# A change to a kernel

A Trainium2 kernel in raw Bass. Each change is traced through the code before it is run; then its result is given, and at the end why.

## The inputs

From the reference program:

~~~python
kernel_name = 'mk_flamingo_gated_d1_seqx_r4_68bb3c'
~~~

The reference program's inputs, by name, type and shape:

~~~text
x: float32 [16, 112, 512]
ctx_512: float32 [16, 375, 128]
g_xattn: float32 [1]
g_ffn: float32 [1]
L0_xattn_Wq: float32 [2048, 512]
L0_xattn_w_kc_q: float32 [16, 128, 384]
L0_xattn_w_kc_kv: float32 [16, 128, 128]
L0_xattn_W_qr: float32 [16, 384, 64]
L0_xattn_W_kr: float32 [16, 128, 64]
L0_xattn_Wo: float32 [512, 2048]
L0_ffn_gate_w: float32 [64, 512]
L0_ffn_gu_w: float32 [64, 256, 512]
L0_ffn_dp_w: float32 [64, 512, 128]
L0_ffn_sh_gate_w: float32 [128, 512]
L0_ffn_sh_up_w: float32 [128, 512]
L0_ffn_sh_down_w: float32 [512, 128]
L0_ffn_sh_gate1_w: float32 [1, 512]
~~~

## The kernel

This version passes the check below. Parts that the changes do not touch are left out, as marked.

~~~python
from contextlib import ExitStack
import numpy as np
import concourse.bass as bass
from concourse import mybir
F32 = mybir.dt.float32
F32R = mybir.dt.float32r
I32 = mybir.dt.int32
U32 = mybir.dt.uint32
ALU = mybir.AluOpType
ACT = mybir.ActivationFunctionType
AX_X = mybir.AxisListType.X
B, S, C = 16, 112, 512
L, D = 375, 128
H, K, Q, R = 16, 128, 384, 64
E, I, TOP = 64, 128, 8
EPS = 1e-5
P = 128
CJ = C // P
QC = 3
QW = Q // QC
QH = Q // 2
PERM = np.concatenate([np.arange(QW), QH + np.arange(QW), np.arange(QW, QH), QH + np.arange(QW, QH)])
LJ, LP = 3, L // 3
GB = 4
NG = B // GB
GT = GB * S
ROWS = H * S
# ... lines 28 to 38 stand in the diff
def rope_tables(length, dim):
    inv = (1.0 / np.float32(10000.0) ** (np.arange(0, dim, 2, dtype=np.float32) / np.float32(dim))).astype(np.float32)
    f = (np.arange(length, dtype=np.float32)[:, None] * inv[None, :]).astype(np.float32)
    sin = np.repeat(np.sin(f), 2, axis=-1).astype(np.float32)
    cos = np.repeat(np.cos(f), 2, axis=-1).astype(np.float32)
    return sin, cos
def shape_constants():
    sq, cq = rope_tables(S, Q)
    sk, ck = rope_tables(L, D)
    sr = np.concatenate([-sq[:, :QH], sq[:, QH:]], axis=1)
    skn = np.concatenate([-sk[:, :D // 2], sk[:, D // 2:]], axis=1)
    cq, sr = cq[:, PERM], sr[:, PERM]
    sr[:, 2 * QW:] = np.concatenate([sr[:, -QW // 2:], sr[:, 2 * QW:-QW // 2]], axis=1)
    qt = lambda a: np.ascontiguousarray(a.T.reshape(QC, QW, S).transpose(1, 0, 2))
    lt = lambda a: np.ascontiguousarray(a.reshape(LJ, LP, D).transpose(1, 0, 2))
    tri = np.triu(np.ones((S, S), np.float32), 1)
    return {
        "c_cos_q": qt(cq), "c_sin_q": qt(sr), "c_cos_k": lt(ck), "c_sin_k": lt(skn),
        "c_ident": np.eye(P, dtype=np.float32),
        "c_before": tri,
        "c_ones": np.ones((S, P), np.float32),
# ... lines 60 to 62 left out
        "c_table": np.stack([np.tile(B * S + np.arange(SPAN, dtype=np.int32) % CAP, E).view(np.float32),
                             (YR + np.repeat(np.arange(E, dtype=np.int32), SPAN) * CAP
                              + np.tile(np.arange(SPAN, dtype=np.int32) % CAP, E)).astype(np.int32).view(np.float32),
# ... lines 66 to 71 left out
        "c_caps": np.asarray(CAPS, np.float32)[None, :],
        "c_caps_whole": np.asarray(CAPS, np.int32)[None, :],
        "c_pad_rows": np.zeros((CAP, C), np.float32),
    }
NQ = NG * H
CONTEXT_AT, FOLD_AT = 8, 2
NBK = -(-RT // 4)
TB = 4
TURN_LAG, ATTEND_LAG = 4, 2
ROPE_STEPS = ("cos", "sin left", "sin right", "add", "high", "low")
ROPE_AT = {5 + n: step for n, step in enumerate(ROPE_STEPS)}
ALL_LAGS = TURN_LAG + ATTEND_LAG + 1
HALF = GB // 2 * RT + ALL_LAGS
PASSES = [tuple(range(g * GB, (g + 1) * GB)) for g in range(NG - 1)] + [(B - 4, B - 3), (B - 2, B - 1)]
STEPS = ("norm", "turn", "router", "choose", "rank", "place", "scatter low", "scatter high")
STORE_LAG = 4
LEFT = (2, 2, 1, 0)
START = {2: (0, 12, 20, 28), 1: (0, 9, 18, 28)}
SCATTERS = {"scatter low": range(TOP // 2), "scatter high": range(TOP // 2, TOP),
            **{f"scatter {k}": range(k, k + 1) for k in range(TOP)}}
# ... lines 92 to 97 stand in the diff
def left_over(g):
    return [*range((g + 1) * GB - LEFT[g], (g + 1) * GB)]
def slots(g, i):
    at = START[LEFT[g]][i]
    whole = {"turn": at + 2, "router": at + 4, "choose": at + 5, "rank": at + 7, "place": at + 8,
             **{f"scatter {k}": at + 9 + k for k in range(TOP)}}
    return {"stats": max(0, at - 2), "norm": max(1, at - 1), **(whole if i < GB - LEFT[g] else {})}
def between(g, slot):
    if g == 0:
        return []
    return [(step, (g - 1) * GB + i) for i in range(GB) for step, at in slots(g - 1, i).items() if at == slot]
def beside(p, h):
    if p == 0 or p >= NG:
        return []
    at = ({"turn": 0, "router": 2, "rank": 6},) if LEFT[p - 1] == 1 else \
        ({"turn": 0, "router": 1, "rank": 3}, {"turn": 2, "router": 4, "rank": 7})
    return [(step, b) for b, heads in zip(left_over(p - 1), at) for step, head in heads.items() if head == h]
LATE = {HALF + 2 + n * 3 // 2: (STEPS[n % len(STEPS)], B - GB + n // len(STEPS)) for n in range(2 * len(STEPS))}
B1, B2 = B - 2, B - 1
END = [("stats", B1), ("keep", B2), ("norm", B1), ("stats", B2), ("norm", B2), ("turn", B1), ("router", B1), ("turn", B2),
       ("choose", B1), ("rank", B1), ("router", B2), ("place", B1), ("scatter low", B1), ("scatter high", B1),
# ... lines 119 to 124 stand in the diff
    g, t = n // (GB * RT), n % (GB * RT) + 2
    if g == NG - 1 and HALF <= t:
        if n % 2 and t - HALF in POOL_FREE:
            return "pool"
        return ("act", "dve")[n % 2]
    return "pool"
SCALED = {}
for _n in range(B * RT):
    SCALED[_n] = scaled_by(_n), sum(scaled_by(m) == scaled_by(_n) for m in range(_n + 1))
def route_banks(b):
    if b >= B1:
        return b - B1, 2 + b - B1, 4 + b - B1
    if b in left_over(b // GB):
        return (3, 6, 7) if LEFT[b // GB] == 1 else (0, 1 + b % 2, 3)
    return 7, 7 if b >= B - GB else 6, 7
def x_bank(b):
    return 4 + b if b < GB else 7
def block_end(blk):
    return min(TB * blk + TB - 1, RT - 1)
def attend_at(t):
# ... lines 145 to 149 left out
def rows_until(x):
    return sum(TILES[y][1] for y in range(x % NXE, x + 1, NXE))
def rows_put(x):
    return sum(TILES[y][1] for y in range(x % NY, x + 1, NY))
def build(nc, a, out):
    with ExitStack() as ctx:
# ... lines 156 to 159 left out
        bank = [ctx.enter_context(nc.psum_tensor(f"bank{i}", [P, 512], F32)) for i in range(8)]
# ... lines 161 to 164 left out
        xn2_dram = nc.dram_tensor("xn2_dram", [B * S + CAP, C], F32).ap()
        table = nc.dram_tensor("table", [E * SPAN, 3], F32).ap()
        parts = nc.dram_tensor("parts", [YR + E * CAP, C], F32).ap()
# ... lines 168 to 173 left out
        before = kept("before", [S, S])
# ... lines 175 to 196 left out
        token_w = kept("token_w", [P, CJ, E + 1 + 2 * I])
        shared_out = kept("shared_out", [I, C])
# ... lines 199 to 208 left out
        wq_s = [[sb(f"wq_s{i}{p}", [P, CJ, K], F32R) for p in "hl"] for i in range(2)]
        wcq_s = [[sb(f"wcq_s{i}{p}", [K, Q], F32R) for p in "hl"] for i in range(2)]
        wkv = [sb(f"wkv{i}", [K, D]) for i in range(NO)]
        v_w = [[sb(f"v_w{i}{p}", [D, C], F32R) for p in "hl"] for i in range(2)]
        with ExitStack() as wo_ctx:
            wo = [wo_ctx.enter_context(nc.sbuf_tensor(f"wo{i}", [K, C], F32)) for i in range(NO)]
        v_w += [[sb(f"v_w{i}{p}", [D, C], F32R) for p in "hl"] for i in range(2, NV)]
        xn_t = [sb(f"xn_t{p}", [P, CJ, GB, S], F32R) for p in "hl"]
# ... lines 217 to 220 left out
        kv_r = [[sb(f"kv_r{i}{p}", [LP, LJ, D], F32R) for p in "hl"] for i in range(2)]
        kv_t = [[sb(f"kv_t{i}{p}", [D, L + 1], F32R) for p in "hl"] for i in range(2)]
# ... lines 223 to 239 left out
        with ExitStack() as turn_ctx:
            def turn_sb(name, shape, dt=F32):
                return turn_ctx.enter_context(nc.sbuf_tensor(name, shape, dt))
            q_hk = [[turn_sb(f"q_hk{i}{p}", [K, GT], F32R) for p in "hl"] for i in range(2)]
            q_rope = [turn_sb(f"q_rope{i}", [QW, QC, GT]) for i in range(2)]
            q_sin = turn_sb("q_sin", [QW, QC, GT])
            w_m = [turn_sb(f"w_m{i}", [R, Q + D]) for i in range(NF)]
        prob = [sb(f"prob{i}", [P, L]) for i in range(NP)]
        prob_t = [[sb(f"prob_t{i}{p}", [LP, LJ, TB * P], F32R) for p in "hl"] for i in range(2)]
        q_t = [sb(f"q_t{p}", [D, GB, H, S], F32R) for p in "hl"]
        def q_rows(part, b, at, width):
            return q_t[part][:, b % GB, :, :].rearrange("d h s -> d (h s)")[:, at:at + width]
        att_ctx.close()
        with ExitStack() as expert_ctx:
            def expert_sb(name, shape, dt=F32):
                return expert_ctx.enter_context(nc.sbuf_tensor(name, shape, dt))
            w_gu = [expert_sb(f"w_gu{i}", [P, CJ, 2 * I]) for i in range(NE)]
            w_dp = [expert_sb(f"w_dp{i}", [I, C]) for i in range(NE)]
            w_gu_s = [[expert_sb(f"w_gu_s{i}{p}", [P, CJ, 2 * I], F32R) for p in "hl"] for i in range(2)]
            w_dp_s = [[expert_sb(f"w_dp_s{i}{p}", [I, C], F32R) for p in "hl"] for i in range(3)]
            xg_t = [[expert_sb(f"xg_t{i}{p}", [P, CJ * CAP], F32R) for p in "hl"] for i in range(2)]
# ... lines 261 to 267 stand in the diff
        sh_t = [kept(f"sh_t{i}", [P, I]) for i in range(2)]
        sh_v = [kept(f"sh_v{i}", [P, I]) for i in range(2)]
        sh_w = [kept(f"sh_w{i}", [P, I]) for i in range(2)]
        sh_wt = [kept(f"sh_wt{i}", [I, P]) for i in range(2)]
        x_g = [kept(f"x_g{i}", [P, 3, C]) for i in range(NXE)]
        y_sb = [[kept(f"y_sb{i}{t}", [P, C]) for t in range(3)] for i in range(NY)]
        t_rows = [kept(f"t_rows{i}", [P, 3, 3]) for i in range(NROW)]
        base_all = kept("base_all", [P, CT, C])
        base_in = [base_all[:, i, :] for i in range(CT)]
        xs_all = kept("xs_all", [P, CT, C])
        xs = [xs_all[:, i, :] for i in range(CT)]
        l_entry = kept("l_entry", [TR, 3])
        l_xt = kept("l_xt", [P, CJ, TR])
        s_first, s_const, s_late, s_zero = sem("s_first"), sem("s_const"), sem("s_late"), sem("s_zero")
        s_const_k = sem("s_const_k")
        s_tanh, s_pad = sem("s_tanh"), sem("s_pad")
        s_wm_ld = [sem(f"s_wm_ld{i}") for i in range(NF)]
        s_m, s_m_copy, s_m_st = sem("s_m"), sem("s_m_copy"), [sem(f"s_m_st{i}") for i in range(NW)]
        s_wo = [sem(f"s_wo{i}") for i in range(NO)]
        s_vf, s_v_st = sem("s_vf"), [sem(f"s_v_st{i}") for i in range(2)]
# ... lines 288 to 316 left out
        s_ws_a, s_ws_v = sem("s_ws_a"), sem("s_ws_v")
        s_xg = [sem(f"s_xg{i}") for i in range(NXE)]
        s_et, s_et_a, s_et_v = sem("s_et"), sem("s_et_a"), sem("s_et_v")
        s_gate = sem("s_gate")
        s_gu, s_tanh_e, s_inner, s_down = sem("s_gu"), sem("s_tanh_e"), sem("s_inner"), sem("s_down")
        s_y = sem("s_y")
        s_put = [sem(f"s_put{i}") for i in range(NY)]
        lp = {n: sem(f"s_loop_{n}") for n in ("load", "gather", "turn", "turned", "gu", "tanh", "half",
                                              "inner", "down", "y", "stored")}
# ... lines 326 to 337 left out
        def wait_rows_put(eng):
            for x in range(E - NY, E):
                eng.wait_ge(s_put[x % NY], 16 * rows_put(x))
# ... lines 341 to 343 left out
        def behind_loop(eng, body):
            eng.wait_ge(s_rounds, 6)
            n = eng.value_load(rounds[0:1, 0:1], min_val=0, max_val=-(-(B * S - min(CAPS)) // TR))
# ... lines 347 to 351 left out
        def sync(sp):
# ... lines 353 to 524 left out
            def load_expert(x):
                e = sp.value_load(order[0:1, x:x + 1], min_val=0, max_val=E - 1)
                if x >= NE:
                    sp.wait_ge(s_ws_v, 2 * (x - NE + 1))
# ... lines 529 to 532 left out
            def load_rows(x):
                e = sp.value_load(order[0:1, x:x + 1], min_val=0, max_val=E - 1)
                size, n = TILES[x]
                if x >= NROW:
                    sp.wait_ge(s_put[(x - NROW) % NY], 16 * rows_put(x - NROW))
                sp.dma_start(t_rows[x % NROW][0:size, 0:n, :], table.rearrange("(e m) w -> e m w", m=SPAN)
                             [bass.ds(e, 1), 0:size * n, :].rearrange("one (p t) w -> p (one t) w", t=n))\
# ... lines 540 to 559 left out
            def body(eng, r, x):
                e = eng.value_load(order[0:1, bass.ds(x, 1)], min_val=0, max_val=E - 1)
                cap = eng.value_load(caps_whole[0:1, bass.ds(x, 1)], min_val=min(CAPS), max_val=CAP)
# ... lines 563 to 566 left out
                eng.dma_start(l_entry[:], table[bass.ds(e * SPAN + cap + r * TR, TR), :]).then_inc(lp["load"], 16)
# ... lines 568 to 584 left out
        def tensor(pe):
            def products(out_ap, weights, moving, first, last):
                (wh, wl), (mh, ml) = weights, moving
                pe.matmul(out_ap, wh, mh, start=first, stop=False)
                pe.matmul(out_ap, wh, ml, start=False, stop=False)
                return pe.matmul(out_ap, wl, mh, start=False, stop=last)
# ... lines 591 to 602 left out
            def turn_context(b):
# ... lines 604 to 610 left out
                elif b == B - GB + 1:
                    pe.wait_ge(s_route, NR * (B - GB - LEFT[NG - 2]))
                elif b == B - 1:
# ... lines 614 to 619 left out
            def project(g, h):
# ... lines 621 to 634 left out
                for j in range(CJ):
                    m = products(bank[0][:, 0:GT], [w[:, j, :] for w in wq_s[n % 2]],
                                 [x[:, j, :, :].rearrange("p b s -> p (b s)") for x in xn_t], j == 0, j == CJ - 1)
                m.then_inc(s_qp, 1)
            def latent(g, h):
# ... lines 640 to 649 left out
                for c in range(QC):
# ... lines 651 to 653 left out
                    products(bank[1 + m % 4][0:QW, 0:GT], [w[:, c * QW:(c + 1) * QW] for w in wcq_s[n % 2]],
# ... lines 655 to 683 left out
            def score_tile(g, b, t):
# ... lines 685 to 691 left out
                products(bank[n % 3][:, 0:L + 1], [q_rows(p, b, t * P, P) for p in range(2)],
                         [k[:] for k in kv_t[b % 2]], True, True).then_inc(s_score, 1)
            def turn_tile(b, t):
                n = b * RT + t
                bk = 3 + n % 2
# ... lines 697 to 703 left out
                for j in range(LJ):
                    m = pe.transpose(bank[bk][0:LP, j * P:(j + 1) * P], prob[n % NP][:, j * LP:(j + 1) * LP], ident[:])
                m.then_inc(s_pt, 1)
            def attend(g, b, blk):
                n, width = b * NBK + blk, min(TB, RT - TB * blk) * P
                bk = 5 + n % 2
# ... lines 710 to 719 left out
                for j in range(LJ):
                    m = products(bank[bk][:, 0:width], [k[:, j, :] for k in kv_r[b % 2]],
                                 [p[:, j, 0:width] for p in prob_t[n % 2]], j == 0, j == LJ - 1)
                m.then_inc(s_ctx, 1)
            def project_out(p):
# ... lines 725 to 730 left out
                elif p == NG - 1:
# ... lines 732 to 734 left out
                for h in range(H):
# ... lines 736 to 739 left out
                    for b in batches:
                        m = products(bank[4 + b % GB][0:S, :], [q[:, b % GB, h, :] for q in q_t],
                                     [v[:] for v in v_w[n % NV]], h == 0, h == H - 1)
                    m.then_inc(s_o, 1)
            def finish(step, b):
                turned, logits, ranks = route_banks(b)
                if step == "turn":
# ... lines 747 to 749 left out
                    elif b == B - GB:
                        pe.wait_ge(s_kt_lo, B - 1)
                        pe.wait_ge(s_route, NR * b)
                    elif b in left_over(b // GB):
                        pe.wait_ge(s_x2t, b)
                    elif b < B - GB:
                        pe.wait_ge(s_route, NR * (b - 1) + R_RANKED)
                    elif b < B1:
# ... lines 758 to 817 left out
                        attend(g, g * GB + b, blk)
                    if t < GB * RT:
                        b, i = g * GB + t // RT, t % RT
                        if i == 7 and b + GB < B:
                            turn_x(b + GB)
                        if i == 11 and b + 1 < B:
                            turn_context(b + 1)
                project_out(g if g < NG - 1 else NG)
            for step, b in END:
                finish(step, b)
            def turn(x):
                size, tiles = TILES[x]
                pe.wait_ge(s_xg[x % NXE], 16 * rows_until(x))
                for t in range(tiles):
                    n = FIRST[x] + t
                    if n >= 3:
                        pe.wait_ge(s_et_v, n - 2)
                    for j in range(CJ):
                        m = pe.transpose(bank[n % 3][:, j * size:(j + 1) * size], x_g[x % NXE][0:size, t, j * P:(j + 1) * P],
                                         ident[0:size, 0:size])
# ... lines 838 to 868 stand in the diff
                    m = eng.transpose(bank[0][:, j * TR:(j + 1) * TR], x_g[0][0:TR, 0, j * P:(j + 1) * P], ident[0:TR, 0:TR])
                m.then_inc(lp["turn"], 1)
                take(eng, "turned")
                for bk, at in ((2, 0), (3, I)):
                    for j in range(CJ):
                        m = eng.matmul(bank[bk][:, 0:TR], w_gu[0][:, j, at:at + I], l_xt[:, j, :],
                                       start=(j == 0), stop=(j == CJ - 1))
                m.then_inc(lp["gu"], 1)
                take(eng, "inner")
                eng.matmul(bank[6][0:TR, :], e_inner[0][:, 0:TR], w_dp[0][:], start=True, stop=True)\
                   .then_inc(lp["down"], 1)
            behind_loop(pe, body)
            def turn_base(i):
                if i == 0:
                    pe.wait_ge(s_base_in, 32 + 32)
                if i >= 2:
                    pe.wait_ge(s_x2t, B + i - 1)
                for j in range(CJ):
                    m = pe.transpose(bank[i % 2][:, j * P:(j + 1) * P], xs[i][:, j * P:(j + 1) * P], ident[:])
                m.then_inc(s_x2tr, 1)
            def shared_in(i):
# ... lines 890 to 892 left out
                for j in range(CJ):
                    m = pe.matmul(bank[2 + i % 2][:, 0:1 + 2 * I], xs_t[i % 2][:, j, :], token_w[:, j, E:E + 1 + 2 * I],
# ... lines 895 to 915 left out
        def vector(dve):
# ... lines 917 to 924 left out
            def norm_x(b):
# ... lines 926 to 929 left out
                dve.tensor_scalar(xn1[b % 2][:], x_sb[b % NX][:], st[:, 6:7], st[:, 0:1], ALU.subtract, ALU.mult)\
# ... lines 931 to 935 left out
            def turn_context(b):
                high, low = kv_t[b % 2]
                dve.wait_ge(s_kt_hi, b + 1)
                dve.tensor_tensor(low[:, 0:L], bank[7][:, 0:L], high[:, 0:L], ALU.subtract).then_inc(s_kt_lo, 1)
            def project(n):
                high, low = q_hk[n % 2]
                dve.wait_ge(s_hk_hi, n + 1)
                dve.tensor_tensor(low[:], bank[0][:, 0:GT], high[:], ALU.subtract).then_inc(s_hk_lo, 1)
            def split_wcq(n):
                high, low = wcq_s[n % 2]
                dve.wait_ge(s_wcq_hi, n + 1)
                dve.tensor_tensor(low[:], wcq[n % NW][:], high[:], ALU.subtract).then_inc(s_wcq_lo, 1)
            def fold_v(h):
                high, low = v_w[h % 2]
                dve.wait_ge(s_v_hi, h + 1)
                dve.tensor_tensor(low[:], bank[7][:], high[:], ALU.subtract).then_inc(s_v_lo, 1)
            def latent(n):
                rope, half = q_rope[n % 2], QW // 2
                for c in range(QC):
# ... lines 955 to 964 left out
                    dve.tensor_tensor(rope[:, c, :].rearrange("p (b s) -> p b s", b=GB), src,
                                      cos_q[:, c, :].unsqueeze(1).to_broadcast([QW, GB, S]), ALU.mult).then_inc(s_rope, 1)
                    for at, to, size in ((0, 0, QW),) if c < 2 else ((0, half, half), (half, 0, half)):
                        table = sin_q[at:at + size, other, :].unsqueeze(1).to_broadcast([size, GB, S])
                        dve.tensor_tensor(q_sin[to:to + size, other, :].rearrange("p (b s) -> p b s", b=GB),
                                          src[at:at + size], table, ALU.mult).then_inc(s_rope, 1)
# ... lines 971 to 988 left out
            def normalise(n):
                i = n % NP
                if SCALED[n][0] == "dve":
                    dve.wait_ge(s_inv, n + 1)
                    dve.tensor_scalar(prob[i][:], prob[i][:], row_inv[:, i:i + 1], None, ALU.mult)\
                       .then_inc(s_scaled["dve"], 1)
            def split_low(b, t):
                n = b * RT + t
                high, low = (p[:, :, (t % TB) * P:(t % TB + 1) * P] for p in prob_t[(b * NBK + t // TB) % 2])
                dve.wait_ge(s_pt_hi, n + 1)
                dve.tensor_tensor(low, bank[3 + n % 2][0:LP, 0:LJ * P].rearrange("p (j r) -> p j r", j=LJ), high,
# ... lines 1000 to 1020 left out
            def keep_x2(b):
# ... lines 1022 to 1024 left out
                dve.scalar_tensor_tensor(x[:], bank[4 + b % GB][0:S, :], tanh_g[0:S, 0:1], x[:], ALU.mult, ALU.add)\
                   .then_inc(s_x2, 1)
            def choose(b):
                at, lg = NR * b, bank[route_banks(b)[1]][0:S, 0:E]
                dve.wait_ge(s_token, b + 1)
                if b:
                    dve.wait_ge(s_route, at)
                dve.max(top[:], lg).then_inc(s_route, 1)
                dve.wait_ge(s_route, at + R_TOP)
# ... lines 1034 to 1036 left out
                dve.wait_ge(s_route, at + R_LEFT)
                dve.tensor_tensor(mask[:], left[:], lg, ALU.not_equal).then_inc(s_route, 1)
                dve.tensor_copy(pair[:, 0, :], top_i[:]).then_inc(s_route, 1)
                dve.tensor_scalar(small[:, 0:1], top[:, 0:1], -1.0, None, ALU.mult).then_inc(s_route, 1)
                dve.wait_ge(s_route, at + R_CHOSEN)
# ... lines 1042 to 1046 left out
                dve.wait_ge(s_route, at + R_EACH + 1)
                dve.tensor_tensor(small[:, 3:4], small[:, 2:3], tanh_g[0:S, 1:2], ALU.mult).then_inc(s_route, 1)
                dve.wait_ge(s_route, at + R_EACH + 2)
                if b >= 2:
                    dve.wait_ge(s_tab[b % 2], 16 * TOP * (b // 2))
                dve.tensor_scalar(entry[b % 2][:, :, 2], pair[:, 1, :], small[:, 3:4], None, ALU.mult).then_inc(s_route, 1)
                dve.tensor_copy(entry[b % 2][:, :, 0:1].bitcast(I32).rearrange("s k one -> s (k one)"),
                                token[:, b:b + 1].to_broadcast([S, TOP])).then_inc(s_route, 1)
                dve.tensor_scalar(entry[b % 2][:, :, 1:2].bitcast(I32).rearrange("s k one -> s (k one)"), own_row[:],
                                  float(b * S * KY), None, ALU.add).then_inc(s_route, 1)
            def place(b):
                at, ranks = NR * b, bank[route_banks(b)[2]][0:S, 0:E]
                dve.wait_ge(s_rank, b + 1)
                dve.tensor_tensor(rank_sb[:], ranks, expert_entries[:], ALU.add).then_inc(s_route, 1)
                dve.wait_ge(s_route, at + R_RANKED)
                dve.tensor_tensor(scratch_e[:], scratch_e[:], rank_sb[:].unsqueeze(1).to_broadcast([S, TOP, E]), ALU.mult)\
                   .then_inc(s_route, 1)
                dve.wait_ge(s_route, at + R_RANKED + 1)
                dve.tensor_reduce(pair[:, 2, :], scratch_e[:], AX_X, ALU.add).then_inc(s_route, 1)
                dve.wait_ge(s_route, at + R_RANKED + 2)
                dve.tensor_copy(pos_i[b % 2][:], pair[:, 2, :]).then_inc(s_route, 1)
                dve.tensor_tensor(count[:], count[:], mask[:], ALU.add).then_inc(s_route, 1)
            def finish(step, b):
# ... lines 1070 to 1073 left out
                if step == "norm":
# ... lines 1075 to 1079 left out
                    dve.tensor_scalar(xn2[b % 2][:], x_sb[b % NX][:], st[:, 6:7], st[:, 0:1], ALU.subtract, ALU.mult)\
# ... lines 1081 to 1085 left out
                if step == "order":
                    dve.wait_ge(s_total, 1)
                    dve.tensor_copy(total[:], bank[6][0:E, 0:E]).then_inc(s_ranked, 1)
                    dve.tensor_tensor(key_own[:], bank[6][0:E, 0:1], lower_own[:], ALU.add).then_inc(s_ranked, 1)
                    dve.tensor_tensor(key[:], bank[6][0:E, E:2 * E], lower_first[:], ALU.add).then_inc(s_ranked, 1)
                    dve.wait_ge(s_ranked, 3)
                    dve.tensor_scalar(above[:], key[:], key_own[:], 0.0, ALU.is_gt, ALU.add, accum_out=place_of[:])\
# ... lines 1093 to 1098 left out
            for part in (*kv_t[0], *kv_t[1]):
                dve.tensor_scalar(part[:, L:L + 1], ident[:, 0:1], 0.0, None, ALU.mult).then_inc(s_pad, 1)
# ... lines 1101 to 1164 left out
                        place(b)
                project_out(g if g < NG - 1 else NG)
            for step, b in END:
                finish(step, b)
            dve.tensor_tensor(excess[:], bank[7][0:1, E:2 * E], caps[:], ALU.subtract).then_inc(s_rounds, 1)
            dve.wait_ge(s_rounds, 1)
            dve.tensor_scalar(excess[:], excess[:], (TR - 1) / 2, 1.0 / TR, ALU.add, ALU.mult).then_inc(s_rounds, 1)
            dve.wait_ge(s_rounds, 2)
            dve.tensor_reduce(most[:, 0:1], excess[:], AX_X, ALU.max).then_inc(s_rounds, 1)
            dve.wait_ge(s_rounds, 3)
            dve.tensor_scalar(most[:, 1:2], most[:, 0:1], ROUND, -ROUND, ALU.add, ALU.add).then_inc(s_rounds, 1)
            dve.wait_ge(s_rounds, 4)
            dve.tensor_scalar(most[:, 2:3], most[:, 1:2], 0.0, None, ALU.max).then_inc(s_rounds, 1)
            dve.wait_ge(s_rounds, 5)
            dve.tensor_copy(rounds[:], most[:, 2:3]).then_inc(s_rounds, 1)
            def turn(x):
                size, tiles = TILES[x]
                high, low = (t[:, 0:CJ * CAPS[x]].rearrange("p (j t) -> p j t", j=CJ) for t in xg_t[x % 2])
                for t in range(tiles):
                    n, part = FIRST[x] + t, slice(t * size, (t + 1) * size)
# ... lines 1185 to 1221 stand in the diff
                                         ALU.mult).then_inc(lp["half"], 1)
                take(eng, "half")
                eng.scalar_tensor_tensor(e_inner[0][:, 0:TR], e_half[0][:, 0:TR], 0.5, bank[3][:, 0:TR], ALU.mult,
                                         ALU.mult).then_inc(lp["inner"], 1)
            behind_loop(dve, body)
            def shared_product(i):
                gate, up = (bank[2 + i % 2][:, 1 + k * I:1 + (k + 1) * I] for k in range(2))
                weight = shared_gate[i % 2]
                dve.wait_ge(s_sh_tanh, NQ + 2 * (i + 1))
                dve.scalar_tensor_tensor(weight[:, 1:2], weight[:, 0:1], 1.0, tanh_quarter[:], ALU.add, ALU.mult)\
                   .then_inc(s_sh_v, 1)
                dve.scalar_tensor_tensor(sh_v[i % 2][:], sh_t[i % 2][:], 1.0, gate, ALU.add, ALU.mult).then_inc(s_sh_v, 1)
                dve.wait_ge(s_sh_v, NQ + 2 * (i + 1))
                if i >= 2:
                    dve.wait_ge(s_sh_tr, NQ + i - 1)
                dve.scalar_tensor_tensor(sh_w[i % 2][:], sh_v[i % 2][:], weight[:, 1:2], up, ALU.mult, ALU.mult)\
                   .then_inc(s_sh_w, 1)
            def add_six(i):
                k = p_in[i % NC]
                dve.wait_ge(s_p_in[i % NC], 16 * (i // NC + 1))
                dve.tensor_tensor(k[:, 0:4, :], k[:, 0:4, :], k[:, 4:8, :], ALU.add).then_inc(s_p_add, 1)
                dve.wait_ge(s_p_add, B + 2 * i + 1)
                dve.tensor_tensor(k[:, 0:2, :], k[:, 0:2, :], k[:, 2:4, :], ALU.add).then_inc(s_p_add, 1)
            def add_base(i):
# ... lines 1246 to 1248 left out
                dve.tensor_tensor(o[:], o[:], bank[5 + i % 3][:], ALU.add).then_inc(s_p_sum, 1)
            AHEAD = 2
            dve.tensor_scalar(tanh_quarter[:], tanh_g[:, 1:2], 0.25, None, ALU.mult).then_inc(s_pad, 1)
# ... lines 1252 to 1259 left out
        def scalar(act):
            def turn_x(b):
# ... lines 1262 to 1264 left out
                act.activation(xn_t[0][:, :, b % GB, :],
                               bank[x_bank(b)][:, 0:CJ * S].rearrange("p (j s) -> p j s", j=CJ), ACT.Copy).then_inc(s_xhi, 1)
            def high_context(b):
# ... lines 1268 to 1270 left out
                act.activation(kv_r[b % 2][0][:], kv_full[:], ACT.Copy).then_inc(s_krope, 1)
            def turn_context(b):
# ... lines 1273 to 1275 left out
                act.activation(kv_t[b % 2][0][:, 0:L], bank[7][:, 0:L], ACT.Copy).then_inc(s_kt_hi, 1)
            def split_wq(n):
                if n < H:
# ... lines 1279 to 1282 left out
                    act.activation(wq_s[n % 2][0][:], wq[n % NW][:], ACT.Copy).then_inc(s_wq_hi, 1)
            def split_wcq(n):
                if n < H:
# ... lines 1286 to 1289 left out
                    act.activation(wcq_s[n % 2][0][:], wcq[n % NW][:], ACT.Copy).then_inc(s_wcq_hi, 1)
            def project(n):
# ... lines 1292 to 1294 left out
                act.activation(q_hk[n % 2][0][:], bank[0][:, 0:GT], ACT.Copy).then_inc(s_hk_hi, 1)
            def to_context(n):
# ... lines 1297 to 1300 left out
                act.activation(q_t[0][:, :, h, :], bank[5][:, 0:GT].rearrange("p (b s) -> p b s", b=GB), ACT.Copy)\
                   .then_inc(s_qd_hi, 1)
            def fold_m(h):
# ... lines 1304 to 1307 left out
                act.activation(m_w[h % NW][:], bank[6][0:QW, 0:QC * D].rearrange("p (c d) -> p c d", d=D), ACT.Copy)\
# ... lines 1309 to 1317 left out
            def normalise(n):
                i = n % NP
                if SCALED[n][0] == "act":
                    act.wait_ge(s_inv, n + 1)
                    act.activation(prob[i][:], prob[i][:], ACT.Copy, scale=row_inv[:, i:i + 1])\
                       .then_inc(s_scaled["act"], 1)
            def split_high(b, t):
# ... lines 1325 to 1328 left out
                act.activation(prob_t[blk % 2][0][:, :, (t % TB) * P:(t % TB + 1) * P],
                               bank[3 + n % 2][0:LP, 0:LJ * P].rearrange("p (j r) -> p j r", j=LJ), ACT.Copy)\
                   .then_inc(s_pt_hi, 1)
            def keep_context(b, blk):
                n, width = b * NBK + blk, min(TB, RT - TB * blk) * P
                act.wait_ge(s_ctx, n + 1)
                act.activation(q_rows(0, b, blk * TB * P, width), bank[5 + n % 2][:, 0:width], ACT.Copy)\
                   .then_inc(s_ctx_hi, 1)
            def fold_v(h):
# ... lines 1338 to 1340 left out
                act.activation(v_w[h % 2][0][:], bank[7][:], ACT.Copy).then_inc(s_v_hi, 1)
            def finish(step, b):
                if step == "turn":
# ... lines 1344 to 1346 left out
                    act.activation(xn2_t[:], bank[route_banks(b)[0]][:, 0:CJ * S].rearrange("p (j s) -> p j s", j=CJ),
                                   ACT.Copy).then_inc(s_x2t, 1)
# ... lines 1349 to 1355 left out
            for g in range(NG):
# ... lines 1357 to 1375 left out
                if g == 0:
                    act.wait_ge(s_late, 240)
                    act.activation(tanh_g[:], gates[:], ACT.Tanh).then_inc(s_tanh, 1)
                for t in range(GB * RT + ALL_LAGS):
# ... lines 1380 to 1395 left out
                    if t < GB * RT:
                        b, i = g * GB + t // RT, t % RT
                        if i == 7 and b + GB < B:
                            turn_x(b + GB)
                        if ROPE_AT.get(i) == "high" and b + 1 < B:
                            high_context(b + 1)
                        if i == 11 and b + 1 < B:
                            turn_context(b + 1)
                if 0 < g < NG - 1:
                    for b in left_over(g - 1):
                        finish("turn", b)
                        finish("choose", b)
            for step, b in END:
                finish(step, b)
            act.wait_ge(s_route, NR * B)
            def turn(x):
                size, tiles = TILES[x]
                high = xg_t[x % 2][0][:, 0:CJ * CAPS[x]].rearrange("p (j t) -> p j t", j=CJ)
                for t in range(tiles):
                    n = FIRST[x] + t
                    act.wait_ge(s_et, n + 1)
                    if x >= 2:
                        act.wait_ge(s_gu, x - 1)
# ... lines 1419 to 1429 stand in the diff
            def inner(x):
# ... lines 1431 to 1455 stand in the diff
                   .then_inc(lp["turned"], 1)
                take(eng, "gu")
                eng.activation(e_tanh[0][:, 0:TR], bank[2][:, 0:TR], ACT.Tanh, scale=0.5).then_inc(lp["tanh"], 1)
                take(eng, "down")
                eng.activation(y_sb[0][0][0:TR, :], bank[6][0:TR, :], ACT.Copy, scale=l_entry[:, 2:3]).then_inc(lp["y"], 1)
            behind_loop(act, body)
            def base_turn(i):
                act.wait_ge(s_x2tr, B + i + 1)
                if i >= 2:
                    act.wait_ge(s_token, B + i - 1)
                act.activation(xs_t[i % 2][:], bank[i % 2][:, 0:CJ * P].rearrange("p (j s) -> p j s", j=CJ), ACT.Copy)\
                   .then_inc(s_x2t, 1)
            def shared_tanh(i):
                act.wait_ge(s_token, B + i + 1)
                if i >= 2:
                    act.wait_ge(s_sh_w, NQ + i - 1)
                act.activation(sh_t[i % 2][:], bank[2 + i % 2][:, 1:1 + I], ACT.Tanh, scale=0.5).then_inc(s_sh_tanh, 1)
                act.activation(shared_gate[i % 2][:, 0:1], bank[2 + i % 2][:, 0:1], ACT.Tanh, scale=0.5)\
                   .then_inc(s_sh_tanh, 1)
            def shared_turn(i):
# ... lines 1476 to 1478 left out
                act.activation(sh_wt[i % 2][:], bank[4][:, 0:P], ACT.Copy).then_inc(s_sh_wt, 1)
# ... lines 1480 to 1486 left out
        def gpsimd(pool):
            def spread(st, s_bn, s_rs, b):
                pool.wait_ge(s_bn, 2 * (b + 1))
                pool.tensor_scalar(st[:, 0:1], st[:, 7:8], EPS, None, ALU.add).then_inc(s_rs, 1)
                pool.wait_ge(s_rs, 2 * b + 1)
                pool.tensor_tensor(st[:, 0:1], st[:, 0:1], minus_half[0:S, :], ALU.pow).then_inc(s_rs, 1)
            def split_wq(n):
                if n < H:
                    high, low = wq_s[n % 2]
                    pool.wait_ge(s_wq_hi, n + 1)
                    pool.tensor_tensor(low[:], wq[n % NW][:], high[:], ALU.subtract).then_inc(s_wq_lo, 1)
            def rope_context(b, step):
                hd = D // 2
                if step == "cos":
# ... lines 1501 to 1506 left out
                    pool.tensor_tensor(kv_full[:], kv_raw[:], cos_k[:], ALU.mult).then_inc(s_krope, 1)
                if step == "sin left":
                    pool.tensor_tensor(kv_tmp[:, :, 0:hd], kv_raw[:, :, hd:D], sin_k[:, :, 0:hd], ALU.mult).then_inc(s_krope, 1)
                if step == "sin right":
                    pool.tensor_tensor(kv_tmp[:, :, hd:D], kv_raw[:, :, 0:hd], sin_k[:, :, hd:D], ALU.mult).then_inc(s_krope, 1)
                if step == "add":
                    pool.wait_ge(s_krope, 6 * b + 3)
                    pool.tensor_tensor(kv_full[:], kv_full[:], kv_tmp[:], ALU.add).then_inc(s_krope, 1)
                if step == "low":
                    high, low = kv_r[b % 2]
                    pool.wait_ge(s_krope, 6 * b + 5)
                    pool.tensor_tensor(low[:], kv_full[:], high[:], ALU.subtract).then_inc(s_krope, 1)
            def latent(n):
                o = q_rope[n % 2]
                for c in range(QC):
                    pool.wait_ge(s_rope, ROPES * n + (4, 4, 7)[c])
                    pool.tensor_tensor(o[:, c, :], o[:, c, :], q_sin[:, c, :], ALU.add).then_inc(s_radd, 1)
            def normalise(n):
                i = n % NP
                if SCALED[n][0] == "pool":
                    pool.wait_ge(s_inv, n + 1)
                    pool.tensor_tensor(prob[i][:], prob[i][:], row_inv[:, i:i + 1].to_broadcast([P, L]), ALU.mult)\
# ... lines 1529 to 1546 left out
            for g in range(NG):
                for h in range(H + 2):
# ... lines 1549 to 1555 left out
                    if g == 0 and h == CONTEXT_AT - 1:
                        rope_context(0, "low")
# ... lines 1558 to 1561 left out
                for t in range(GB * RT + ALL_LAGS):
                    if g == NG - 1 and t == HALF:
                        for b in left_over(NG - 2):
                            finish("scatter low", b)
                            finish("scatter high", b)
# ... lines 1567 to 1577 left out
                if 0 < g < NG - 1:
                    for b in left_over(g - 1):
                        finish("scatter low", b)
                        finish("scatter high", b)
                project_out(g if g < NG - 1 else NG)
            for step, b in END:
                finish(step, b)
            wait_attention_over(pool)
            def gather(x):
                size, tiles = TILES[x]
                pool.wait_ge(s_rows[x % NROW], 16 * (x // NROW + 1))
                if x >= NXE:
                    pool.wait_ge(s_et, FIRST[x - NXE + 1])
                for t in range(tiles):
                    pool.indirect_dma_start(x_g[x % NXE][0:size, t, :], None, xn2_dram, bass.IndirectOffsetOnAxis(
                        ap=t_rows[x % NROW][0:size, t, 0:1].bitcast(I32), axis=0)).then_inc(s_xg[x % NXE], 16)
            def put(x):
                size, tiles = TILES[x]
                for t in range(tiles):
                    pool.wait_ge(s_y, FIRST[x] + t + 1)
                    pool.indirect_dma_start(parts, bass.IndirectOffsetOnAxis(
                        ap=t_rows[x % NROW][0:size, t, 1:2].bitcast(I32), axis=0), y_sb[x % NY][t][0:size, :], None)\
# ... lines 1600 to 1610 stand in the diff
                                       bass.IndirectOffsetOnAxis(ap=l_entry[:, 0:1].bitcast(I32), axis=0))\
                   .then_inc(s_loop_gather, 16)
                eng.wait_ge(s_loop_gather, (r * E + x + 1) * 16)
                eng.nop().then_inc(lp["gather"], 1)
                take(eng, "y")
                eng.indirect_dma_start(parts, bass.IndirectOffsetOnAxis(ap=l_entry[:, 1:2].bitcast(I32), axis=0),
                                       y_sb[0][0][0:TR, :], None).then_inc(s_loop_put, 16)
                eng.wait_ge(s_loop_put, (r * E + x + 1) * 16)
                eng.nop().then_inc(lp["stored"], 1)
            behind_loop(pool, body)
            for i in range(CT):
                k = p_in[i % NC]
                pool.wait_ge(s_p_add, B + 2 * (i + 1))
                if i >= NC:
                    pool.wait_ge(s_p_out[i % NC], p_out_from + 16 * (i // NC))
                pool.tensor_tensor(p_sum[i % NC][:], k[:, 0, :], k[:, 1, :], ALU.add).then_inc(s_p_pair, 1)
        block = ctx.enter_context(nc.Block())
        block.sync(sync)
        block.tensor(tensor)
        block.vector(vector)
        block.scalar(scalar)
        block.gpsimd(gpsimd)
def lay_out(x, ctx_512, g_xattn, g_ffn, L0_xattn_Wq, L0_xattn_w_kc_q, L0_xattn_w_kc_kv, L0_xattn_W_qr, L0_xattn_W_kr,
# ... lines 1634 to 1636 left out
    arrays = {
# ... lines 1638 to 1649 left out
        "w_gu": np.asarray(L0_ffn_gu_w).reshape(E, 2 * I, CJ, P).transpose(0, 3, 2, 1),
# ... lines 1651 to 1665 left out
~~~

## The check

Each version is built for the chip and then run in the instruction-level simulator with its race detector on. The run must end, and the outputs must be finite and agree with the reference within bounds. A version can fail by a data race, a semaphore race, a deadlock, NaN or inf, wrong values, a read of memory that it has not written, or a refusal by the build. The simulator fills memory that was never written with NaN and refuses most reads of bytes that still belong to an earlier tile.

## Change 1, to the kernel above

~~~diff
--- before.py
+++ after.py
@@ -28,11 +28,12 @@
 RT = ROWS // P
 SPAN = 2048
 TR = 96
-KINDS = ((4, 96, 3), (8, 92, 3), (8, 128, 2), (12, 120, 2), (16, 112, 2), (8, 104, 2), (8, 96, 2))
+KINDS = ((4, 64, 3), (8, 62, 3), (8, 80, 2), (12, 78, 2),(16,70,2),(16,60,2))
 TILES = [(rows, n) for places, rows, n in KINDS for _ in range(places)]
 CAPS = [rows * n for rows, n in TILES]
 FIRST = [sum(n for _, n in TILES[:i]) for i in range(E + 1)]
 CAP = max(CAPS)
+SHARED_UP = 256
 ROUND = 1.5 * 2 ** 23
 KY = TOP
 YR = B * S * KY
@@ -92,6 +93,7 @@
 NR = 17
 R_TOP, R_LEFT, R_MASK, R_CHOSEN, R_SHIFT, R_EACH, R_RANKED, R_POS, R_COUNT = 1, 3, 4, 5, 6, 7, 13, 16, 17
 NF, NO, NX, NW, NV, NP = 3, 4, 8, 2, 4, 4
+DOWN_LAG = 2
 NE, NROW, NXE, NY, NC = 3, 12, 5, 3, 4
 NG_AHEAD, NROW_AHEAD = 4, 5
 CT = B * S // P
@@ -119,6 +121,8 @@
        ("choose", B2), ("rank", B2), ("place", B2), ("order", B2), ("scatter low", B2), ("scatter high", B2)]
 ROPES = 7
 POOL_FREE = [*range(4, 11), *range(15, 23)]
+def gate_up(x):
+    return ((3, 0), (4, 0)) if TILES[x][1] == 3 else ((3 + x % 2, 0), (3 + x % 2, SHARED_UP))
 def rope_done(m):
     return ROPES * (m // QC) + (2, 4, 7)[m % QC]
 def scaled_by(n):
@@ -261,7 +265,7 @@
             e_tanh = [expert_sb(f"e_tanh{i}", [I, CAP]) for i in range(2)]
             e_half = [expert_sb(f"e_half{i}", [I, CAP]) for i in range(2)]
             e_inner = [expert_sb(f"e_inner{i}", [I, CAP]) for i in range(2)]
-            e_inner_s = [[expert_sb(f"e_inner_s{i}{p}", [I, CAP], F32R) for p in "hl"] for i in range(2)]
+            e_inner_s = [[expert_sb(f"e_inner_s{i}{p}", [I, CAP], F32R) for p in "hl"] for i in range(3)]
         p_in = [kept(f"p_in{i}", [P, KY, C]) for i in range(NC)]
         p_sum = [kept(f"p_sum{i}", [P, C]) for i in range(NC)]
         xs_t = [kept(f"xs_t{i}", [P, CJ, P]) for i in range(2)]
@@ -838,31 +842,35 @@
                     m.then_inc(s_et, 1)
             def inner(x):
                 cap = CAPS[x]
-                pe.wait_ge(s_ws_v, 2 * (x + 1))
+                pe.wait_ge(s_ws_v, 2 * x + 1)
                 pe.wait_ge(s_et_v, FIRST[x + 1])
-                for bk, at in ((3, 0), (4, I)):
-                    if x:
-                        pe.wait_ge(s_inner, 4 * (x - 1) + (1 if bk == 3 else 2))
+                if x and TILES[x - 1][1] == 3:
+                    pe.wait_ge(s_inner, 4 * (x - 1) + 2)
+                elif x:
+                    pe.wait_ge(s_inner, 4 * (x - 2) + 2)
+                for (bk, col), at, done in zip(gate_up(x), (0, I), (s_gate, s_gu)):
                     for j in range(CJ):
-                        m = products(bank[bk][:, 0:cap], [w[:, j, at:at + I] for w in w_gu_s[x % 2]],
+                        m = products(bank[bk][:, col:col + cap], [w[:, j, at:at + I] for w in w_gu_s[x % 2]],
                                      [t[:, j * cap:(j + 1) * cap] for t in xg_t[x % 2]], j == 0, j == CJ - 1)
-                    m.then_inc(s_gate if bk == 3 else s_gu, 1)
+                    m.then_inc(done, 1)
             def down(x):
                 size, tiles = TILES[x]
                 pe.wait_ge(s_inner, 4 * (x + 1))
+                pe.wait_ge(s_ws_v, 2 * x + 2)
                 for t in range(tiles):
-                    if x and t < TILES[x - 1][1]:
-                        pe.wait_ge(s_y, FIRST[x - 1] + t + 1)
-                    products(bank[5 + t][0:size, :], [w[:, t * size:(t + 1) * size] for w in e_inner_s[x % 2]],
+                    n = FIRST[x] + t
+                    if n >= 3:
+                        pe.wait_ge(s_y, n - 2)
+                    products(bank[5 + n % 3][0:size, :], [w[:, t * size:(t + 1) * size] for w in e_inner_s[x % 3]],
                              [w[:] for w in w_dp_s[x % 3]], True, True).then_inc(s_down, 1)
             turn(0)
-            for x in range(E + 1):
+            for x in range(E + DOWN_LAG):
                 if x + 1 < E:
                     turn(x + 1)
                 if x < E:
                     inner(x)
-                if x >= 1:
-                    down(x - 1)
+                if x >= DOWN_LAG:
+                    down(x - DOWN_LAG)
             def body(eng, r, x):
                 take(eng, "gather")
                 for j in range(CJ):
@@ -1185,37 +1193,41 @@
                     dve.wait_ge(s_et_a, n + 1)
                     dve.tensor_tensor(low[:, :, part], bank[n % 3][:, 0:CJ * size].rearrange("p (j t) -> p j t", j=CJ),
                                       high[:, :, part], ALU.subtract).then_inc(s_et_v, 1)
-            def split_expert(x):
+            def split_gate_up(x):
                 high, low = w_gu_s[x % 2]
                 dve.wait_ge(s_ws_a, 2 * x + 1)
                 dve.tensor_tensor(low[:], w_gu[x % NE][:], high[:], ALU.subtract).then_inc(s_ws_v, 1)
+            def split_down(x):
                 high, low = w_dp_s[x % 3]
                 dve.wait_ge(s_ws_a, 2 * x + 2)
                 dve.tensor_tensor(low[:], w_dp[x % NE][:], high[:], ALU.subtract).then_inc(s_ws_v, 1)
             def inner(x):
                 i, cap = x % 2, CAPS[x]
-                high, low = (t[:, 0:cap] for t in e_inner_s[i])
+                gate, up = (bank[bk][:, col:col + cap] for bk, col in gate_up(x))
+                high, low = (t[:, 0:cap] for t in e_inner_s[x % 3])
                 half, both = e_half[i][:, 0:cap], e_inner[i][:, 0:cap]
                 dve.wait_ge(s_tanh_e, x + 1)
-                dve.scalar_tensor_tensor(half, e_tanh[i][:, 0:cap], 1.0, bank[3][:, 0:cap], ALU.add, ALU.mult)\
+                dve.scalar_tensor_tensor(half, e_tanh[i][:, 0:cap], 1.0, gate, ALU.add, ALU.mult)\
                    .then_inc(s_inner, 1)
                 dve.wait_ge(s_inner, 4 * x + 1)
                 dve.wait_ge(s_gu, x + 1)
-                dve.scalar_tensor_tensor(both, half, 0.5, bank[4][:, 0:cap], ALU.mult, ALU.mult).then_inc(s_inner, 1)
+                dve.scalar_tensor_tensor(both, half, 0.5, up, ALU.mult, ALU.mult).then_inc(s_inner, 1)
                 dve.wait_ge(s_inner, 4 * x + 2)
-                if x >= 2:
-                    dve.wait_ge(s_down, FIRST[x - 1])
+                if x >= 3:
+                    dve.wait_ge(s_down, FIRST[x - 2])
                 dve.tensor_copy(high, both).then_inc(s_inner, 1)
                 dve.wait_ge(s_inner, 4 * x + 3)
                 dve.tensor_tensor(low, both, high, ALU.subtract).then_inc(s_inner, 1)
-            split_expert(0)
+            split_gate_up(0)
+            split_down(0)
             turn(0)
-            for x in range(E + 1):
+            for x in range(E):
                 if x + 1 < E:
                     turn(x + 1)
-                    split_expert(x + 1)
-                if x < E:
-                    inner(x)
+                    split_gate_up(x + 1)
+                inner(x)
+                if x + 1 < E:
+                    split_down(x + 1)
             def body(eng, r, x):
                 take(eng, "tanh")
                 eng.scalar_tensor_tensor(e_half[0][:, 0:TR], e_tanh[0][:, 0:TR], 1.0, bank[2][:, 0:TR], ALU.add,
@@ -1419,11 +1431,12 @@
                     act.activation(high[:, :, t * size:(t + 1) * size],
                                    bank[n % 3][:, 0:CJ * size].rearrange("p (j t) -> p j t", j=CJ), ACT.Copy)\
                        .then_inc(s_et_a, 1)
-            def split_expert(x):
+            def split_gate_up(x):
                 act.wait_ge(s_ew[x % NE], 32 * (x // NE + 1))
                 if x >= 2:
                     act.wait_ge(s_gu, x - 1)
                 act.activation(w_gu_s[x % 2][0][:], w_gu[x % NE][:], ACT.Copy).then_inc(s_ws_a, 1)
+            def split_down(x):
                 if x >= 3:
                     act.wait_ge(s_down, FIRST[x - 2])
                 act.activation(w_dp_s[x % 3][0][:], w_dp[x % NE][:], ACT.Copy).then_inc(s_ws_a, 1)
@@ -1431,25 +1444,30 @@
                 act.wait_ge(s_gate, x + 1)
                 if x >= 2:
                     act.wait_ge(s_inner, 4 * (x - 1))
-                act.activation(e_tanh[x % 2][:, 0:CAPS[x]], bank[3][:, 0:CAPS[x]], ACT.Tanh, scale=0.5).then_inc(s_tanh_e, 1)
+                bk, col = gate_up(x)[0]
+                act.activation(e_tanh[x % 2][:, 0:CAPS[x]], bank[bk][:, col:col + CAPS[x]], ACT.Tanh, scale=0.5)\
+                   .then_inc(s_tanh_e, 1)
             def down(x):
                 size, tiles = TILES[x]
                 if x >= NY:
                     act.wait_ge(s_put[x % NY], 16 * rows_put(x - NY))
                 for t in range(tiles):
                     act.wait_ge(s_down, FIRST[x] + t + 1)
-                    act.activation(y_sb[x % NY][t][0:size, :], bank[5 + t][0:size, :], ACT.Copy,
+                    act.activation(y_sb[x % NY][t][0:size, :], bank[5 + (FIRST[x] + t) % 3][0:size, :], ACT.Copy,
                                    scale=t_rows[x % NROW][0:size, t, 2:3]).then_inc(s_y, 1)
-            split_expert(0)
+            split_gate_up(0)
+            split_down(0)
             turn(0)
-            for x in range(E + 1):
+            for x in range(E + DOWN_LAG):
                 if x + 1 < E:
                     turn(x + 1)
-                    split_expert(x + 1)
+                    split_gate_up(x + 1)
                 if x < E:
                     inner(x)
-                if x >= 1:
-                    down(x - 1)
+                if x + 1 < E:
+                    split_down(x + 1)
+                if x >= DOWN_LAG:
+                    down(x - DOWN_LAG)
             def body(eng, r, x):
                 take(eng, "turn")
                 eng.activation(l_xt[:], bank[0][:, 0:CJ * TR].rearrange("p (j t) -> p j t", j=CJ), ACT.Copy)\
@@ -1600,11 +1618,11 @@
                         .then_inc(s_put[x % NY], 16)
             for x in range(NG_AHEAD):
                 gather(x)
-            for x in range(E + 1):
+            for x in range(E + DOWN_LAG):
                 if x + NG_AHEAD < E:
                     gather(x + NG_AHEAD)
-                if x >= 1:
-                    put(x - 1)
+                if x >= DOWN_LAG:
+                    put(x - DOWN_LAG)
             def body(eng, r, x):
                 take(eng, "load", 48)
                 eng.indirect_dma_start(x_g[0][0:TR, 0, :], None, xn2_dram,
~~~

### Trace

1. Hunks in order.
- KINDS shrinks: places 0-3 (64,3), 4-11 (62,3), 12-19 (80,2), 20-31 (78,2), 32-47 (70,2), 48-63 (60,2). CAPS become 192, 186, 160, 156, 140, 120; CAP goes from 288 to 192. `SHARED_UP = 256` is new.
- `DOWN_LAG = 2` and `gate_up(x)` are new: banks 3 and 4 for three-tile places, else one bank `3 + x % 2` at columns 0 and 256.
- `e_inner_s` gets three slots.
- PE: new waits in `inner` and `down`, down bank `5 + n % 3`, lag 2.
- DVE and ACT: `split_expert` splits in two, `split_down(x + 1)` moves after `inner(x)`, new bank indices.
- Pool: `put` lags by 2.

2. Shapes. Places: 4+8+8+12+16+16 = 64 = E. FIRST[12] = 36, FIRST[64] = 36+104 = 140. The turn uses at most `CJ * size` = 320 of 512 columns. The up half ends at 256+160 = 416. Inputs appear to have I = 128 partitions for `bank[bk][:, ...]`, matching `e_tanh` `[I, CAP]`; with `E, I, TOP = 64, 128, 8` this agrees. The expert buffers shrink with CAP, apart from the third `e_inner_s` slot: 3·2·768 = 4608 bytes, the same as 2·2·1152.

3. Split counts. ACT and DVE both issue gu(0), dn(0), gu(1), dn(1), so gu(x) is increment 2x+1 and dn(x) is 2x+2. PE `inner` waits `2 * x + 1`, `down` waits `2 * x + 2`. The SP wait `2 * (x - NE + 1)` still means dn(x-3) is done. All counts line up.

4. Bank reuse across experts. After a three-tile place, `pe.wait_ge(s_inner, 4 * (x - 1) + 2)` covers both DVE reads of x-1. At x = 12 the bank is 3, x-1 = 11 is three-tile, so that wait applies. At x = 13 the bank is 4, last read by DVE for x = 11; the wait is `4 * 11 + 2`. At x = 63 the wait is 4·61+2 for bank 4. ACT's tanh of x-2 precedes `half` through `s_tanh_e`. These are ordered.

5. Written-bits in the shared bank. The gate group finishes its 12 matmuls before the up group's `start=True` in the same bank. The Trainium skill, page "PSUM — Partial Sum Buffer", states that such a first matmul clears bits and not data, and that matmuls complete in program order. The gate values survive and nothing accumulates onto them afterwards.

6. Does anything read the shared bank while PE still writes it? Take x = 12, bank 3.
- PE writes `bank[3][:, 0:160]` and the last matmul increments `s_gate` to 13.
- PE goes straight on to `bank[3][:, 256:416]`, 12 matmuls, with no wait inside the `zip(gate_up(x), (0, I), (s_gate, s_gu))` loop; the last increments `s_gu`.
- ACT `inner(12)`: `act.wait_ge(s_gate, x + 1)`, `act.wait_ge(s_inner, 4 * (x - 1))`, then Tanh reads `bank[3][:, 0:160]`.
- Earlier ACT waits on `s_gu` in trip 12 are in `turn(13)` and `split_gate_up(13)`, both `x - 1` = 12, which covers the up group of place 11 only. Line 1430 (`def inner(x):`) is followed directly by the `s_gate` wait, so no unseen wait stands there.
- So ACT's read of bank 3 is unordered against PE's writes to bank 3, on all four quadrants.
- DVE `half` waits only `s_tanh_e`, reads `gate` from bank 3, and only afterwards does `dve.wait_ge(s_gu, x + 1)`. That read is also unordered against the up matmuls.
The same page of the Trainium skill states that two engines on one bank and quadrant collide even at disjoint columns, and that PSUM must be guarded by bank. In the old code gate and up were in banks 3 and 4, so the early `s_gate` signal was safe. Here the conflict exists for every x from 12 to 63.

7. Down banks. `bank[5 + n % 3]` was last used by tile n-3; ACT's copy of it raises `s_y` to n-2, and PE waits `n - 2`. ACT reads `5 + (FIRST[x] + t) % 3` after `s_down >= n + 1`. For x = 12: n = 36, 37, banks 5, 6; x = 13: banks 7, 5. Ordered.

8. SBUF rings. `e_inner_s[x % 3]` is rewritten after `s_down >= FIRST[x - 2]`, which is all of down(x-3). `w_dp_s[x % 3][0]` is rewritten after the same count on ACT, and the low part follows through `s_ws_a`. `y_sb`, `t_rows` and `x_g` keep their waits on `s_put` and `s_et`.

9. Deadlock. PE trip x: turn(x+1), inner(x), down(x-2). ACT trip x: turn(x+1), gu(x+1), inner(x), dn(x+1), down(x-2). dn(x+1) needs PE down(x-2), which needs DVE inner(x-2), dn(x-2) and ACT's copies from down(x-3) in trip x-1; within down(x-2), tile t waits only for tiles n-3, all in earlier places. ACT gu(x+1) needs the load of x+1, which needs DVE dn(x-2) from trip x-3. Pool trip x: gather(x+4) needs PE turn(x-1), put(x-2) needs ACT trip x; PE turn(x+1) needs gather(x+1) from Pool trip x-3. ACT down(x) needs put(x-3). The SP interleaving of loads is left out (lines 540 to 559). No cycle shows in the printed lines.

10. Overflow loop. Tokens per expert average 1792·8/64 = 224; summed caps are 768+1488+1280+1872+2240+1920 = 9568, below 14336. So `rounds` is at least 1 and the `behind_loop` bodies run. Reads reach `cap + r * TR + TR`, at most 192 + 18·96 = 1920 for the bound ceil(1672/96) = 18, inside SPAN 2048. Filler entries point at pad rows with `% CAP`, which do not repeat within 96 rows since CAP is 192. The entry waits of the loop and `take` are left out (lines 326 to 351, 563 to 584). This loop comes after the expert phase, so anything in it is met later than step 6.

11. Weighing. Shapes, counts, rings and down banks close. The one certain gap in the printed lines is step 6: from place 12 on, ACT's Tanh and DVE's `half` read a PSUM bank that PE is still writing at columns 256 onward, with only `s_gate` between them. It is missing ordering on every schedule, and it precedes the overflow loop. A possible fault in the now active loop ranks second. The forecast is a data race of the PSUM bank-conflict kind; a pass would need the detector to compare bytes only.

Verdict before the run: it fails with a data race (chance of passing: 17 in 100).

### Result

The version failed with a data race.

~~~text
PsumBankConflict: PSUM bank conflict (core 0): Activation READ(bank3) and the earlier PE WRITE(bank3) both use PSUM bank 3, partitions 0-31, and nothing orders them: the earlier instruction is PE instruction #5126 and engine Activation is only synchronized with PE instructions through #5114.
Prior Instruction I-10727 :  PE Matmult out=[dt.float32@bank3_set+256:[[512, 128], [1, 160]]] in=[dt.float32r@xg_t0h_set+480:[[768, 128], [1, 160]], dt.float32r@w_gu_s0l_set+896:[[1024, 128], [1, 128]]] start_tensor_calc=False stop_tensor_calc=True tile_size=(128, 128) tile_position=(0, 0)  update:S[s_gu]++1
Current Instruction I-21745 : ACT Activation wait:S[s_inner]>=44 out=[dt.float32@e_tanh0_set:[[192, 128], [1, 160]]] in=[dt.float32@bank3_set:[[512, 128], [1, 160]], 0, 0.5, 0] func=ActivationFunctionType.Tanh  update:S[s_tanh_e]++1
~~~

## Trying a fix

Step 6 found it: `s_inner>=44` is ACT's wait at x = 12, #5114 closes the gate group, and #5126, twelve matmuls later, closes the up group at `bank3_set+256`. ACT must wait for `s_gu` on shared banks; DVE's `half` then follows through `s_tanh_e`.

~~~diff
--- before.py
+++ after.py
@@ -1442,5 +1442,5 @@
                 act.activation(w_dp_s[x % 3][0][:], w_dp[x % NE][:], ACT.Copy).then_inc(s_ws_a, 1)
             def inner(x):
-                act.wait_ge(s_gate, x + 1)
+                act.wait_ge(s_gate if TILES[x][1] == 3 else s_gu, x + 1)
                 if x >= 2:
                     act.wait_ge(s_inner, 4 * (x - 1))
~~~

From place 12 on, Tanh starts after both groups have left the bank, and `half` waits for Tanh, so both readers are ordered. PE `inner(x)` needs only DVE reads of earlier places, so the later wait closes no cycle. Three-tile places keep `s_gate`. The remaining risk is the overflow loop, now with at least one round because the summed caps are 9568, whose entry waits and loads are partly left out. That weighs moderately. Chance of passing: 77 in 100.

The patched version passed the check.

The run confirms that waiting for `s_gu` orders both readers behind the up group; the patched version was not run on a chip. It cures the fault, giving up Tanh's overlap with those matmuls for two-tile places. PE could instead hold the up group until `half` is done. The forecast's "only DVE reads of earlier places" is false: PE `inner(x)` also waits for DVE's splits of place x, which still precede DVE's `inner(x)`.

## Why change 1 failed

The rule is in the message and in the Trainium skill, page "PSUM — Partial Sum Buffer": two engines must not use one bank and quadrant at once, even at disjoint columns. On trn2 that raises a collision error and colliding reads mostly return wrong data, so an overlap on a chip would raise that error and could give wrong values (not run).

The `s_gate` wait was safe before the change because gate and up lay in different banks.

The trace in hindsight. Step 6 decided it, naming the pair that the run reported.

Step 2 is false in saying that the expert buffers shrink with `CAP`: the weight buffers `w_gu`, `w_dp`, `w_gu_s` and `w_dp_s` do not have `CAP` in their shapes. Step 10 counts the loop's entry waits as left out, but one of them, `eng.wait_ge(s_rounds, 6)`, is printed. Steps 9 and 10 rested in part on left-out lines (SP load order, `take`, loop entry). The patched version keeps that code and passes, which settles deadlock and the overflow loop in the simulator only, for the inputs it ran.

To carry over. When a change packs two matmul outputs into one PSUM bank and quadrant, check that any two accesses to it from different engines among PE, ACT and DVE are ordered, directly or through a chain, whichever comes first. A read may wait for the other group's last matmul, or that group may wait for the read; where the other group is issued after the reader's own, the signal of the reader's own columns alone does not order the two.
